# A change to a kernel

A Trainium2 kernel in raw Bass. Each change is traced through the code before it is run; then its result is given, and at the end why.

## The inputs

From the reference program:

~~~python
kernel_name = 'mk_recurrent_d2_jaxref_r4_d6d27f'
~~~

The reference program's inputs, by name, type and shape:

~~~text
L0_attn_x: float32 [4, 1024, 256]
L0_attn_proj_mat: float32 [16, 128]
L0_attn_wq: float32 [256, 256]
L0_attn_bq: float32 [256]
L0_attn_wk: float32 [256, 256]
L0_attn_bk: float32 [256]
L0_attn_wv: float32 [256, 256]
L0_attn_bv: float32 [256]
L0_attn_wo: float32 [256, 256]
L0_attn_bo: float32 [256]
L0_attn_ln1_g: float32 [256]
L0_attn_ln1_b: float32 [256]
L0_attn_w1: float32 [256, 1024]
L0_attn_b1: float32 [1024]
L0_attn_w2: float32 [1024, 256]
L0_attn_b2: float32 [256]
L0_attn_ln2_g: float32 [256]
L0_attn_ln2_b: float32 [256]
L0_ffn_W_r: float32 [256, 256]
L0_ffn_W_k: float32 [256, 256]
L0_ffn_W_v: float32 [256, 256]
L0_ffn_mu_r: float32 [256]
L0_ffn_mu_k: float32 [256]
L1_attn_W_in: float32 [1024, 256]
L1_attn_conv_w: float32 [512, 4]
L1_attn_conv_b: float32 [512]
L1_attn_W_xproj: float32 [48, 512]
L1_attn_W_dt: float32 [512, 16]
L1_attn_b_dt: float32 [512]
L1_attn_A_log: float32 [512, 16]
L1_attn_D_skip: float32 [512]
L1_attn_W_out: float32 [256, 512]
L1_ffn_gate_W: float32 [256, 8]
L1_ffn_gate_b: float32 [8]
L1_ffn_W1: float32 [8, 256, 512]
L1_ffn_b1: float32 [8, 512]
L1_ffn_W2: float32 [8, 512, 256]
L1_ffn_b2: float32 [8, 256]
L1_ffn_ln_gamma: float32 [256]
L1_ffn_ln_beta: float32 [256]
~~~

## The kernel

This version passes the check below. Parts that the changes do not touch are left out, as marked.

~~~python
import numpy as np
from contextlib import ExitStack
import concourse.bass as bass
from concourse import mybir
F32 = mybir.dt.float32
BF16 = mybir.dt.bfloat16
I32 = mybir.dt.int32
ALU = mybir.AluOpType
ACT = mybir.ActivationFunctionType
AX = mybir.AxisListType
B, L, D = 4, 1024, 256
P = 128
# ... lines 13 to 44 left out
def sequence():
    seq = [(0, j) for j in PRE]
    for b in range(B):
        seq += [(b, j) for j in body()]
        n = [(b + 1, j) for j in PRE] if b + 1 < B else []
        if not n:
            seq += [(b, ("mx", m)) for m in range(2 * KD)]
# ... lines 52 to 56 left out
def phase_a(nc, g):
# ... lines 58 to 63 left out
    with ctx:
        def sb(name, shape, dt=F32):
            return ctx.enter_context(nc.sbuf_tensor(name, shape, dt))
        def sem(name):
            return ctx.enter_context(nc.semaphore(name))
# ... lines 69 to 114 left out
        aw_in = sem("w_in"); id_in = sem("ident_in"); c_in = sem("cols_in"); a_in = sem("attention_w_in"); p_in = sem("p_in")
        vb_ok = sem("v_bias_ok"); xb_ok = sem("x_bias_ok"); sb_ok = sem("s_bias_ok")
        r_ok = sem("r_ok"); vv_ok = sem("vv_ok"); gl_ok = sem("gl_ok"); mx_ok = sem("mx_ok")
        proj_in = sem("proj_in"); proj_split = sem("proj_split"); prep = sem("prep")
        xin_in = sem("xin_in"); xres_in = sem("xres_in"); stored = sem("stored")
        full = [sem(f"full{i}") for i in range(3)]
        dve = sem("dve_chain")
        xn_ok = sem("xn_ok"); x2_ok = sem("x2_ok"); xh_ok = sem("xh_ok"); s1_ok = sem("s1_ok")
        tr_ok = sem("tr_ok"); hi_ok = sem("hi_ok"); r1_ok = sem("r1_ok"); mid_ok = sem("mid_ok"); lo_ok = sem("lo_ok")
        part_out = [sem(f"part_out{i}") for i in range(2)]; st_in = [sem(f"stack_in{i}") for i in range(2)]
        v_ok = sem("v_ok")
        turns_a = sem("turns_by_act"); turns_v = sem("turns_by_dve"); rr_ok = sem("rr_ok"); ra_ok = sem("ra_ok")
        feat_ok = sem("feat_ok"); feat_used = sem("feat_used")
        kv_ok = sem("kv_ok"); kvs_ok = sem("kvs_ok"); kv_turned = sem("kv_turned"); at_ok = sem("at_ok")
        h_ok = sem("h_ok"); mix_ok = sem("mix_ok"); part_ok = sem("mix_parts"); th_ok = sem("th_ok")
        kr_ok = sem("kr_ok"); kact_ok = sem("kact_ok"); out_ok = sem("out_ok"); g_ok = sem("g_ok")
        x1_ok = sem("x1_ok"); xnT_ok = sem("xnT_ok"); lg_ok = sem("lg_ok")
# ... lines 132 to 153 left out
        for m in range(2 * KD):
            READ["mx", m] = (mx_ok, 0, m + 1)
# ... lines 156 to 165 left out
        with nc.Block() as block:
            @block.sync
            def _(sp):
                def load(dst, src, s=aw_in):
                    sp.dma_start(dst, src).then_inc(s, 16)
# ... lines 171 to 204 left out
                def batch(b, last):
# ... lines 206 to 208 left out
                    if not last:
# ... lines 210 to 213 left out
                    if last:
# ... lines 215 to 219 left out
                    if not last:
# ... lines 221 to 226 left out
                    if not last:
# ... lines 228 to 241 left out
            def _(pool):
# ... lines 243 to 249 left out
                def add_bias(t, i, n, ok):
                    nc.gpsimd.tensor_tensor(t, t, bias[:, i:i + 1, :].to_broadcast([P, n, D]), ALU.add).then_inc(ok, 1)
# ... lines 252 to 263 left out
                def mixture(b, i):
                    dst = (xr, xk)[i]
                    for k in range(KD):
                        nc.gpsimd.tensor_scalar(dst[:, k, :], xnT[:, k, 0:L], omu[:, i, k:k + 1], None, ALU.mult).then_inc(part_ok, 1)
                        nc.gpsimd.tensor_scalar(aT[:, k, :], xnT[:, k, 1:L + 1], cols[:, 6 + i, k:k + 1], None, ALU.mult).then_inc(part_ok, 1)
                    for k in range(KD):
                        pool.wait_ge(part_ok, (b * 2 + i) * 2 * KD + 2 * k + 2)
                        nc.gpsimd.tensor_tensor(dst[:, k, :], dst[:, k, :], aT[:, k, :], ALU.add).then_inc(mix_ok, 1)
# ... lines 272 to 291 left out
            def layer_norm_stats(v_, link, src, ready=None):
# ... lines 293 to 302 left out
                v_.tensor_scalar(var, mv[:, :, 1], EPS, None, ALU.add).then_inc(dve, 1)
# ... lines 304 to 306 left out
                v_.tensor_scalar(y.bitcast(I32), h.bitcast(I32), -1.0, RSQRT_SEED, ALU.mult, ALU.add).then_inc(dve, 1)
                link(1)
                for _ in range(3):
# ... lines 310 to 313 left out
                    v_.scalar_tensor_tensor(y, y2, 1.5, y, ALU.add, ALU.mult).then_inc(dve, 1)
                    link(1)
            def normalise(v_, dst, src, ok):
                for t in range(TB):
                    v_.tensor_scalar(dst[:, t, :], src[:, t, :], mv[:, t, 0:1], rs[:, 1, t:t + 1],
                                     ALU.subtract, ALU.mult).then_inc(ok, 1)
            @block.vector
            def _(dv):
                v_ = nc.vector
                def prepare():
                    dv.wait_ge(c_in, 16 * 8)
                    v_.tensor_scalar(omu[:, :, :], cols[:, 6:8, :], -1.0, 1.0, ALU.mult, ALU.add).then_inc(proj_split, 1)
# ... lines 326 to 347 left out
                def remainder(b, q):
# ... lines 349 to 353 left out
                    v_.scalar_tensor_tensor(fc[:, q % 3, :], slot(b, name, m)[:, :], cols[:, "qk".index(name), m:m + 1], parts[:, q % 2, 0, :],
                                            ALU.add, ALU.subtract).then_inc(r1_ok, 1)
                def batch(b, last):
# ... lines 357 to 360 left out
                    def whole_turns(s):
# ... lines 362 to 365 left out
                        v_.tensor_scalar(fs[:, s % NF_, :], slot(b, *job)[:, :], ROUND, None, ALU.add).then_inc(turns_v, 1)
# ... lines 367 to 405 left out
                    def attended(t):
                        if t % 4 == 0:
                            i = t // 4
                            wait_full(dv, b, "wo", i)
                            v_.tensor_tensor(four(s1, i), slot(b, "wo", i)[:, :], four(xn, i), ALU.add).then_inc(s1_ok, 1)
# ... lines 411 to 415 left out
                    for i in range(2):
                        dv.wait_ge(vv_ok, b * 2 + i + 1)
                        v_.scalar_tensor_tensor(four(v, i), four(v, i), 1.0, xr[:, i, :], ALU.add, ALU.mult).then_inc(out_ok, 1)
                    if not last:
# ... lines 420 to 423 left out
                    for c in range(NC_):
                        wait_full(dv, b, "w2", c)
                        v_.tensor_tensor(four(s1, c), slot(b, "w2", c)[:, :], four(s1, c), ALU.add).then_inc(s1_ok, 1)
# ... lines 427 to 432 left out
                    v_.tensor_tensor(s1[:, :, :], s1[:, :, :], xres[:, :, :], ALU.add).then_inc(x1_ok, 1)
                    dv.wait_ge(x1_ok, b + 1)
                    if not last:
# ... lines 436 to 439 left out
                    if not last:
# ... lines 441 to 445 left out
                    assert n[0] == (DVE_LINKS if last else DVE_LINKS + 2 * LN_LINKS)
# ... lines 447 to 458 left out
            def _(ac):
                A = nc.scalar.activation
                four = lambda ap, i: ap[:, 4 * i:4 * i + 4, :].rearrange("p t d -> p (t d)")
                def copy_transposed(b, name, c, dst, ok, **scale):
                    wait_full(ac, b, name, c)
                    for k in range(KD):
                        i = A(dst(k), slot(b, name, c)[:, k * CH:(k + 1) * CH], ACT.Identity, **{n: f(k) for n, f in scale.items()})
# ... lines 466 to 510 left out
                def batch(b, last):
# ... lines 512 to 547 left out
                    if last:
                        for m in range(2 * KD):
                            wait_full(ac, b, "mx", m)
                            A(xi4[:, m, 3:3 + L], slot(b, "mx", m)[:, :], ACT.Identity).then_inc(mx_ok, 1)
# ... lines 552 to 559 left out
            def _(pe):
# ... lines 561 to 633 left out
                def batch(b, last):
# ... lines 635 to 738 left out
                    if last:
                        pe.wait_ge(g["m_in_ok"], 16)
                        pe.wait_ge(g["m_x_in"], 16)
                        for m in range(2 * KD):
                            by_channel(b, ("mx", m), w_in, xT)
# ... lines 744 to 752 left out
KI = DI // P
STEPS = KI * NS
NBB, NCB, NH, NU = 3, 4, 3, KI + 1
# ... lines 756 to 812 left out
GROUP = 3
# ... lines 814 to 816 left out
NR, NF, LAG, NX = 6, 9, 6, 8
FINISH = [[n - LAG] if n >= LAG - 1 else [] for n in range(NTILE)]
FINISH[NTILE - 2] = [NTILE - 8, NTILE - 7]
FINISH[NTILE - 1] = [NTILE - 6, NTILE - 5, NTILE - 4]
def phase_me(nc, g):
    AT = half_jobs()
    with ExitStack() as ctx:
        def sb(name, shape, dt=F32):
            return ctx.enter_context(nc.sbuf_tensor(name, shape, dt))
        def sem(name):
            return ctx.enter_context(nc.semaphore(name))
# ... lines 828 to 834 left out
            v = v if dt is F32 else v.bitcast(dt)
            if len(shape) == 2:
                return v.rearrange("p (a b) -> p a b", b=shape[1])
            if len(shape) == 3:
                return v.rearrange("p (a b c) -> p a b c", b=shape[1], c=shape[2])
            return v
        w_in = part(early, 0, [KD, 2 * DI])
        xT = part(early, 2 * L, [KD, L])
        tapd = part(early, 4 * L, [KI, DC, P])
        sig = part(early, 6 * L, [2, L])
        cb = part(rows, 0, [NCB, L])
        bb = part(rows, NCB * L, [NBB, L])
        soft = part(rows, 7 * L, [L])
        h = part(late, 0, [NH, L])
        pr = part(late, 3 * L, [NH, L])
        dB = part(late, 6 * L, [2, L])
        dt = part(late, 8 * L, [2, L])
        w_bc, w_dt, acol, taps, vecs, one, ident = (g[n] for n in ("w_bc", "w_dt", "acol", "taps", "vecs", "one", "ident_m"))
        w_out = sb("mw_out", [P, KI, D])
        dus = sb("dus", [P, L])
        xi = sb("m_xi", [P, 2, DC - 1 + L])
        zu = sb("m_zu", [P, NU, 2, L])
        zs, u = zu[:, :, 0, :], zu[:, :, 1, :]
        yT = sb("m_yT", [P, KI, L])
        bc = sb("m_bc", [2 * NS, L])
        dr = sb("m_dr", [2 * DR, L])
        so = sb("m_so", [P, TB, D])
        pos = sb("pos", [P, 2, NT], I32)
        ent = sb("ent", [P, 2, NT, 4], I32)
        texp = sb("texp", [P, 2, NTILE], I32)
        ext = sb("ext", [P, 2, NTILE, 4], I32)
        gamma = sb("gamma", [P, 2, D])
        b1c = sb("e_b1c", [P, E * HE // P])
        taken = [0]
        def table(shape, dt=F32):
            at = taken[0]
            taken[0] += int(np.prod(shape))
            assert taken[0] <= 8 * L
            return part(late, at, shape, dt)
        eidx_i = table([NT, E], I32); eidx = table([NT, E]); jidx_i = table([NTILE, E], I32); jidx = table([NTILE, E])
        keep = table([E, NT]); one8 = table([E]); m8 = table([NT]); ex = table([NT, E])
        srt = table([NT, 8]); srti = table([NT, 8], mybir.dt.uint32); idf = table([NT, 2])
        oh = table([NT, E]); tot = table([E, NT]); inc = table([E, NT]); a8 = table([NT, E]); cnt = table([4, E])
        jge = table([NTILE, E]); jf = table([NTILE]); posf = table([NT])
        tri = table([P]); ones = table([P]); ipad = table([NTILE, 4], I32)
        e_w1 = part(early, 0, [KD, E * HE])
        e_w2 = [xi[:, :, :].rearrange("p m t -> p (m t)")[:, 0:E * D]] + [zu[:, k, :, :].rearrange("p a t -> p (a t)") for k in (1, 2, 3)]
        b2 = zu[:, 4, :, :].rearrange("p a t -> p (a t)")
        f = part(rows, 0, [NF, D])
        mx = part(rows, NF * D, [NX, 2 * D])
        at_e = [0]
        def tile(shape):
            at = at_e[0]
            at_e[0] += int(np.prod(shape))
            assert at_e[0] <= 8 * L
            return part(late, at, shape)
        rest = tile([NR - 2, 2 * D]); out1 = tile([3, 2 * D])
        first = part(late, 8 * L, [2, 2 * D])
        row = lambda n: first[:, n % NR, :] if n % NR < 2 else rest[:, n % NR - 2, :]
        xsT = tile([2, KD * P]); ws = tile([2, KD * HE]); hT = tile([2, HE])
        st = sb("st_e", [P, 2, GROUP, 6]); mv = sb("mv_e", [P, 2, GROUP, 2]); rs = sb("rs_e", [P, 4, GROUP]); spare = sb("spare_e", [P, 1])
        Q = [ctx.enter_context(nc.psum_tensor(f"m_Q{i}", [P, 2, CH], F32)) for i in range(4)]
        pT1, pM2a, pM2b, pT2 = Q
        product = lambda q: (pM2a, pM2b)[q // 2 % 2][:, q % 2, 0:D]
        dA, du, _, Y = (q[:, :, :].rearrange("p a b -> p (a b)") for q in Q)
        X = [Q[2][:, i, :] for i in range(2)]
        R0, R1 = Q[3][:, 0, :], Q[3][:, 1, :]
        w_ok, in_ok, x_in = (g[n] for n in ("m_w_in", "m_in_ok", "m_x_in"))
        wo_in = sem("m_wo_in"); skip_ok = sem("m_skip_ok"); dus_ok = sem("m_dus_ok"); prep = sem("m_prep"); diag_ok = sem("m_diag"); a_ok = sem("m_a_ok")
        bc_st = sem("m_bc_stored"); stored = sem("m_stored")
        b_in = [sem(f"m_b_in{i}") for i in range(NBB)]
        c_in = [sem(f"m_c_in{i}") for i in range(NCB)]
        x_full = sem("m_x_full"); x_read = sem("m_x_read")
        sig_ok = sem("m_sig_ok"); silu_ok = sem("m_silu_ok"); soft_ok = sem("m_soft_ok"); dt_ok = sem("m_dt_ok"); du_ok = sem("m_du_ok")
        dA_ok = sem("m_dA_ok"); dB_ok = sem("m_dB_ok")
        h_ok = sem("m_h_ok"); pr_ok = sem("m_pr_ok"); y_full = sem("m_y_full"); yg_ok = sem("m_yg_ok")
        cst = sem("e_const"); rt = sem("e_route"); rt_pe = sem("e_route_pe"); rt_act = sem("e_route_act"); rt_ok = sem("e_route_ok")
        pads = sem("e_pads"); sc = sem("e_scattered"); ext_in = sem("e_ext_in");
        e_in = sem("e_small_in"); w1_in = sem("e_w1_in"); w2_in = sem("e_w2_in"); b2_in = sem("e_b2_in")
        r_in = [sem(f"e_row_in{i}") for i in range(NR)]; mx_in = [sem(f"e_mx_in{i}") for i in range(NX)]
# ... lines 915 to 921 stand in the diff
        turns_of = [len(range(i, NTILE, NR)) for i in range(NR)]
        one_hot_at = []
        with nc.Block() as block:
            @block.sync
            def _(sp):
                sp.dma_start(w_out[:, :, :], g["W_outT"].rearrange("(k p) n -> p k n", p=P)).then_inc(wo_in, 16)
                with nc.allow_non_contiguous_dma(reason="small weights, once"):
                    sp.dma_start(b1c[:, :], g["e_b1"].rearrange("e (k p) -> p (e k)", p=P)).then_inc(e_in, 16)
                for i, n in enumerate(("ln_gamma", "ln_beta")):
                    sp.dma_start(gamma[:, i, :], g[n].rearrange("(a n) -> a n", a=1).to_broadcast([P, D])).then_inc(e_in, 16)
                sp.wait_ge(pads, 1)
                with nc.allow_non_contiguous_dma(reason="16 bytes a row"):
                    for r in range(2):
                        sp.dma_start(g[f"ext{r}_s"].rearrange("(t p) w -> p t w", p=P), ipad).then_inc(pads, 16)
                def store_rows(b):
                    sp.wait_ge(x_read, AT[b, "bc", 0, 1] + 1)
                    sp.dma_start(g["bc_s"][b], bc[:, :]).then_inc(bc_st, 16)
                    sp.wait_ge(bc_st, 16 * (b + 1))
                def next_input(b):
                    sp.wait_ge(x_full, AT[b - 1, "z", 3, 1] + 1)
                    sp.dma_start(xT[:, :, :], g["xn1T_s"][b]).then_inc(x_in, 16)
                def store_out(b):
                    sp.wait_ge(x_read, AT[b, "out", 0, 3] + 1)
                    sp.dma_start(g["mx_s"][b * L:(b + 1) * L, 0:D].rearrange("(t p) d -> p t d", p=P), so[:, :, :]).then_inc(stored, 16)
                def rows_in(b, i):
                    n = b * STEPS + i
                    row = lambda j: g["bc_s"][b, j:j + 1, :].to_broadcast([P, L])
                    if n >= NBB:
                        sp.wait_ge(dB_ok, n - NBB + 1)
                    sp.dma_start(bb[:, n % NBB, :], row(i % NS)).then_inc(b_in[n % NBB], 16)
                    if n >= NCB:
                        sp.wait_ge(pr_ok, n - NCB + 1)
                    sp.dma_start(cb[:, n % NCB, :], row(NS + i % NS)).then_inc(c_in[n % NCB], 16)
                def expert_weights(i):
                    if i in LOAD_W1:
                        e = LOAD_W1.index(i)
                        if e == 0:
                            sp.wait_ge(silu_ok, B * NQT)
                        sp.dma_start(e_w1[:, :, e * HE:(e + 1) * HE], g["e_W1"][e].rearrange("(k p) n -> p k n", p=P)).then_inc(w1_in, 16)
                    if i in LOAD_W2:
                        k = LOAD_W2.index(i)
                        if k == 0:
                            sp.wait_ge(x_full, AT[B - 1, "conv", 3, 1] + 1)
                        else:
                            sp.wait_ge(yg_ok, (B - 1) * KI + k - 1)
                        sp.dma_start(e_w2[k].rearrange("p (e n) -> p e n", e=E), g["e_W2"][:, k * P:(k + 1) * P, :].rearrange("e p n -> p e n")).then_inc(w2_in, 16)
                    if i == LOAD_B2:
                        sp.wait_ge(yg_ok, B * KI - 1)
                        sp.dma_start(b2[:, :], g["e_b2"].rearrange("e n -> (e n)").rearrange("(a n) -> a n", a=1).to_broadcast([P, E * D])).then_inc(b2_in, 16)
                store_rows(0)
                for b in range(B):
                    for i in range(STEPS):
                        rows_in(b, i)
                        if i == (4 if b else 11) and b + 1 < B:
                            next_input(b + 1)
                        if i == 20 and b:
                            store_out(b - 1)
                        if i == 8 and b == B - 1:
                            sp.wait_ge(sc, 64 * 16)
                            with nc.allow_non_contiguous_dma(reason="16 bytes a row"):
                                for r in range(2):
                                    sp.dma_start(ext[:, r, :, :], g[f"ext{r}_s"].rearrange("(t p) w -> p t w", p=P)).then_inc(ext_in, 16)
                        if b == B - 1:
                            expert_weights(i)
                        if i == STEPS - 4 and b + 1 < B:
                            store_rows(b + 1)
                store_out(B - 1)
                for n in range(NTILE):
                    sp.wait_ge(row_ok, 2 * n + 2)
                    sp.dma_start(g["r1_s"][n * P:(n + 1) * P, :], out1[:, n % 3, :]).then_inc(r1_out[n % 3], 16)
                for i in range(NF):
                    sp.wait_ge(og_out[i], 16 * len(range(i, NTILE, NF)))
            @block.gpsimd
            def _(pool):
                nc.gpsimd.memset(xi4[:, :, 0:DC - 1], 0.0).then_inc(prep, 1)
                nc.gpsimd.memset(xi[:, :, 0:DC - 1], 0.0).then_inc(prep, 1)
                nc.gpsimd.memset(dr[:, :], 1.0).then_inc(prep, 1)
                nc.gpsimd.memset(ipad[:, :, :], 0).then_inc(cst, 1)
                pool.wait_ge(cst, 1)
                nc.gpsimd.iota(ipad[:, :, 2], pattern=[[P, NTILE]], base=B * L, channel_multiplier=1).then_inc(pads, 1)
# ... lines 1002 to 1013 left out
                def silu(b, kind, m):
                    q = tile_at(b, kind, m)
                    dst = (u if kind == "conv" else zs)[:, (b * KI + m) % NU, :]
                    pool.wait_ge(sig_ok, 3 * q + 3)
                    nc.gpsimd.tensor_tensor(dst, dst, sig[:, q % 2, :], ALU.mult).then_inc(silu_ok, 1)
                def rate(t):
                    pool.wait_ge(soft_ok, 2 * t + 2)
                    nc.gpsimd.tensor_tensor(dt[:, t % 2, :], dt[:, t % 2, :], soft[:, :], ALU.add).then_inc(dt_ok, 1)
# ... lines 1022 to 1028 left out
                    pool.wait_ge(c_in[n % NCB], 16 * (n // NCB) + 16)
                    if n >= NH:
                        pool.wait_ge(y_full, n - NH + 1)
                    pool.wait_ge(h_ok, n + 1)
                    nc.gpsimd.tensor_tensor(pr[:, n % NH, :], h[:, n % NH, :], cb[:, n % NCB, :], ALU.mult).then_inc(pr_ok, 1)
                def besides(b, m, s):
                    more = b + 1 < B
                    t = b * KI + m
                    if m == 0:
                        if s == 1 and b:
                            silu(b, "z", 3)
                        elif s == 8:
                            rate(t + 1)
                        elif not b and s in (6, 12, 15):
                            silu(0, "z", (6, 12, 15).index(s))
                    elif m == 1:
                        if s == 2 and not b:
                            silu(0, "z", 3)
                        elif s == 9:
                            rate(t + 1)
                        elif s == 11 and more:
                            silu(b + 1, "conv", 0)
                        elif s == 14 and more:
                            silu(b + 1, "z", 0)
                    elif m == 2:
                        if s == 1 and more:
                            silu(b + 1, "conv", 1)
                        elif s == 4 and more:
                            silu(b + 1, "z", 1)
                        elif s == 12:
                            rate(t + 1)
                        elif s == 14 and more:
                            silu(b + 1, "conv", 2)
                    elif more:
                        if s == 2:
                            silu(b + 1, "conv", 3)
                        elif s == 5:
                            silu(b + 1, "z", 2)
                        elif s == 12:
                            rate(t + 1)
                for m in range(KI):
                    silu(0, "conv", m)
                pool.wait_ge(rt_ok, 1)
                pool.wait_ge(pads, 33)
                def enter(i):
                    r, t = divmod(i, NT)
                    nc.gpsimd.indirect_dma_start(g[f"ext{r}_s"], bass.IndirectOffsetOnAxis(ap=pos[:, r, t:t + 1], axis=0),
                                                 ent[:, r, t, :], None).then_inc(sc, 16)
                def index(r, n, i):
                    return bass.IndirectOffsetOnAxis(ap=ext[:, r, n, i:i + 1], axis=0)
                def first_rows(n):
                    nc.gpsimd.indirect_dma_start(row(n)[:, 0:D], None, g["xn1_s"].rearrange("b n d -> (b n) d"), index(0, n, 0)).then_inc(r_in[n % NR], 16)
                for b in range(B):
                    for i in range(STEPS):
                        times_c(b, i)
                        if b in (1, 2) and i % 2:
                            enter(((b - 1) * STEPS + i) // 2)
                        besides(b, i // NS, i % NS)
                        t = b * KI + i // NS
                        if i % NS == DRIVE[i // NS] and t + 1 < B * KI:
                            drive(t + 1)
                        if b == B - 1 and i == STEPS - 8:
                            pool.wait_ge(ext_in, 32)
                            pool.wait_ge(dA_ok, (B * KI - 1) * NS)
                            first_rows(0)
                            first_rows(1)
                pool.wait_ge(yg_ok, B * KI)
                for n in range(2, NTILE):
                    if n >= NR:
                        pool.wait_ge(t1, n - NR + 1)
                        pool.wait_ge(row_ok, 2 * (n - NR) + 2)
                    first_rows(n)
                for i in range(3):
                    pool.wait_ge(r1_out[i], 16 * len(range(i, NTILE, 3)))
                pool.wait_ge(row_ok, 2 * NTILE)
                pool.wait_ge(stored, 16 * B)
                def second_rows(n):
                    if n >= NR:
                        pool.wait_ge(t1, NTILE + n - NR + 1)
                        pool.wait_ge(m2c, NTILE + n - NR + 1)
# ... lines 1109 to 1118 stand in the diff
                        second_rows(n)
                    if 0 <= n - LAG + 2 < NTILE:
                        last_rows(n - LAG + 2)
                    if n >= 2 * LAG:
                        finished(n - 2 * LAG)
            @block.scalar
            def _(ac):
                A = nc.scalar.activation
                ac.wait_ge(w_ok, 16 * g["loads"])
                ac.wait_ge(prep, 3)
                nc.scalar.preload_act_table_set("natural_log_exp_and_others")
                A(acol[:, :, :], acol[:, :, :], ACT.Exp).then_inc(a_ok, 1)
                ac.wait_ge(a_ok, 2)
                def driven(t):
                    if t:
                        ac.wait_ge(dus_ok, t)
                    else:
                        ac.wait_ge(du_ok, 1)
                def evacuate(b, kind, m, c):
                    at = AT[b, kind, m, c]
                    t = b * KI + m
                    ac.wait_ge(x_full, at + 1)
                    src = X[at % 2]
                    if kind == "x":
                        if m >= 2 or b:
                            ac.wait_ge(x_full, AT[b - (m < 2), "conv", (m - 2) % KI, 1] + 1)
                        A(xi[:, m % 2, DC - 1 + c * CH:DC - 1 + (c + 1) * CH], src[:, :], ACT.Identity).then_inc(x_read, 1)
                    elif kind == "conv":
                        if t >= NU:
                            ac.wait_ge(skip_ok, t - NU + 1)
                            driven(t - NU)
                        A(half(u[:, t % NU, :], c), src[:, :], ACT.Identity, bias=vecs[:, 0, m:m + 1]).then_inc(x_read, 1)
                    elif kind == "z":
                        if t >= NU:
                            ac.wait_ge(yg_ok, t - NU + 1)
                        A(half(zs[:, t % NU, :], c), src[:, :], ACT.Identity).then_inc(x_read, 1)
                    elif kind == "bc":
                        if b:
                            ac.wait_ge(bc_st, 16 * b)
                        A(half(dr[0:DR, :], c), src[2 * NS:2 * NS + DR, :], ACT.Identity)
                        A(half(bc[:, :], c), src[0:2 * NS, :], ACT.Identity).then_inc(x_read, 1)
                    elif kind == "dt":
                        if t:
                            ac.wait_ge(dt_ok, t)
                        if t >= 2:
                            driven(t - 2)
                            ac.wait_ge(dA_ok, (t - 1) * NS)
                        A(half(dt[:, t % 2, :], c), src[:, :], ACT.Relu)
                        A(half(soft[:, :], c), src[:, :], ACT.Abs).then_inc(x_read, 1)
                    else:
                        if b:
                            ac.wait_ge(stored, 16 * b)
                        A(so[:, 2 * c:2 * c + 2, :].rearrange("p t d -> p (t d)"), src[:, :], ACT.Identity).then_inc(x_read, 1)
                def sigmoid(b, kind, m, link):
                    q = tile_at(b, kind, m)
                    t = b * KI + m
                    v = sig[:, q % 2, :]
                    if link == 0:
                        ac.wait_ge(x_read, AT[b, kind, m, 1] + 1)
                        if q >= 2:
                            ac.wait_ge(silu_ok, q - 1)
                        A(v, (u if kind == "conv" else zs)[:, t % NU, :], ACT.Exp, scale=-1.0).then_inc(sig_ok, 1)
                    elif link == 1:
                        ac.wait_ge(sig_ok, 3 * q + 1)
                        A(v, v, ACT.Ln, bias=one[:, :]).then_inc(sig_ok, 1)
                    else:
                        ac.wait_ge(sig_ok, 3 * q + 2)
                        A(v, v, ACT.Exp, scale=-1.0).then_inc(sig_ok, 1)
                def softplus(t, link):
                    if link == 0:
                        ac.wait_ge(x_read, AT[t // KI, "dt", t % KI, 1] + 1)
                        A(soft[:, :], soft[:, :], ACT.Exp, scale=-1.0).then_inc(soft_ok, 1)
                    else:
                        ac.wait_ge(soft_ok, 2 * t + 1)
                        A(soft[:, :], soft[:, :], ACT.Ln, bias=one[:, :]).then_inc(soft_ok, 1)
                def decay(b, i):
                    n = b * STEPS + i
                    m = i // NS
                    ac.wait_ge(dt_ok, b * KI + m + 1)
                    if n:
                        ac.wait_ge(h_ok, n)
                    A(dA[:, :], dt[:, (b * KI + m) % 2, :], ACT.Exp, scale=acol[:, m, i % NS:i % NS + 1]).then_inc(dA_ok, 1)
                def drive_out(t):
                    ac.wait_ge(dus_ok, t)
                    ac.wait_ge(dB_ok, t * NS)
                    A(du[:, :], dus[:, :], ACT.Identity).then_inc(du_ok, 1)
                def skip_term(t):
                    if t:
# ... lines 1207 to 1375 left out
                def silu(n):
                    ac.wait_ge(fn, n + 1)
                    A(f[:, n % NF, :], f[:, n % NF, :], ACT.Silu).then_inc(sl, 1)
# ... lines 1379 to 1393 left out
            def _(dv):
# ... lines 1395 to 1413 left out
                def route():
                    dv.wait_ge(rt_act, 1)
                    step(v_.tensor_reduce(m8, ex, AX.X, ALU.add))
# ... lines 1417 to 1430 left out
                    for r in range(2):
# ... lines 1432 to 1439 left out
                        step(v_.tensor_tensor_scan(flat(inc), flat(keep), flat(tot), 0.0, ALU.mult, ALU.add))
                        step(v_.tensor_tensor(tot, inc, tot, ALU.subtract))
                        step(v_.tensor_scalar(cnt[:, 0, :], inc[:, :, NT - 1], 1.0 / P, (P / 2 - 0.5) / P, ALU.mult, ALU.add))
                        step(v_.tensor_scalar(cnt[:, 0, :], cnt[:, 0, :], ROUND, ROUND, ALU.add, ALU.subtract))
                        step(v_.tensor_tensor_scan(cnt[:, 1, :], one8, cnt[:, 0, :], 0.0, ALU.mult, ALU.add))
                        step(v_.tensor_tensor(cnt[:, 2, :], cnt[:, 1, :], cnt[:, 0, :], ALU.subtract))
                        step(v_.tensor_scalar(cnt[:, 2, :], cnt[:, 2, :], float(P), None, ALU.mult))
                        step(v_.tensor_tensor(a8, R0[:, 0:NT * E].rearrange("p (t e) -> p t e", e=E), tot.rearrange("p e t -> p t e"), ALU.add))
                        step(v_.tensor_tensor(a8, a8, over_t(cnt[:, 2, :], NT), ALU.add))
                        step(v_.tensor_tensor(a8, a8, oh, ALU.mult))
                        step(v_.tensor_reduce(posf, a8, AX.X, ALU.add))
                        step(v_.tensor_copy(pos[:, r, :], posf))
                        step(v_.tensor_tensor(jge, jidx, over_t(cnt[:, 1, :], NTILE), ALU.is_ge))
                        step(v_.tensor_reduce(jf, jge, AX.X, ALU.add))
                        step(v_.tensor_scalar(jf, jf, float(E - 1), None, ALU.min))
                        step(v_.tensor_copy(texp[:, r, :], jf))
                    v_.memset(rs[:, 0, 0:1], 0.0).then_inc(rt_ok, 1)
                def times_b(n):
                    t = n // NS
                    dv.wait_ge(b_in[n % NBB], 16 * (n // NBB) + 16)
                    dv.wait_ge(du_ok, t + 1)
                    if n >= 2:
                        dv.wait_ge(h_ok, n - 1)
                    v_.tensor_tensor(dB[:, n % 2, :], du[:, :], bb[:, n % NBB, :], ALU.mult).then_inc(dB_ok, 1)
                def scan(n):
                    dv.wait_ge(dA_ok, n + 1)
                    dv.wait_ge(dB_ok, n + 1)
                    if n >= NH:
                        dv.wait_ge(pr_ok, n - NH + 1)
                    v_.tensor_tensor_scan(h[:, n % NH, :], dA[:, :], dB[:, n % 2, :], 0.0, ALU.mult, ALU.add).then_inc(h_ok, 1)
                def gate(t):
                    dv.wait_ge(y_full, (t + 1) * NS)
                    dv.wait_ge(silu_ok, tile_at(t // KI, "z", t % KI) + 1)
                    if t >= KI:
                        dv.wait_ge(x_full, AT[t // KI - 1, "out", 0, 3] + 1)
                    v_.tensor_tensor(yT[:, t % KI, :], zs[:, t % NU, :], Y[:, :], ALU.mult).then_inc(yg_ok, 1)
                route()
                dv.wait_ge(soft_ok, 2)
                v_.tensor_tensor(dt[:, 0, :], dt[:, 0, :], soft[:, :], ALU.add).then_inc(dt_ok, 1)
                dv.wait_ge(dt_ok, 1)
                dv.wait_ge(silu_ok, tile_at(0, "conv", 0) + 1)
                v_.tensor_tensor(du[:, :], dt[:, 0, :], u[:, 0, :], ALU.mult).then_inc(du_ok, 1)
                times_b(0)
                for n in range(B * STEPS):
                    scan(n)
                    if n + 1 < B * STEPS:
                        times_b(n + 1)
                    if n >= NS and n % NS == 1:
                        gate(n // NS - 1)
                gate(B * KI - 1)
                dv.wait_ge(x_read, AT[B - 1, "part", 0, 3] + 1)
                for c in range(4):
                    at = AT[B - 1, "out", 0, c]
                    dv.wait_ge(x_full, at + 1)
                    v = so[:, 2 * c:2 * c + 2, :].rearrange("p t d -> p (t d)")
                    v_.tensor_tensor(v, X[at % 2], v, ALU.add).then_inc(x_read, 1)
                def boost(n):
                    dv.wait_ge(m2, n + 1)
                    if n >= 3:
                        dv.wait_ge(r1_out[n % 3], 16 * (n // 3))
                    w = ext[:, 0, n, 3:4].bitcast(F32)
                    if n == 0:
                        dv.wait_ge(b2_in, 16)
                    e = dv.value_load(texp[0:1, 0, n:n + 1], min_val=0, max_val=E - 1)
                    m = out1[:, n % 3, D:]
                    v_.tensor_tensor(m, product(n), b2[:, bass.ds(e * D, D)], ALU.add).then_inc(m2c, 1)
                    dv.wait_ge(m2c, n + 1)
                    v_.scalar_tensor_tensor(out1[:, n % 3, 0:D], m, 0.5, row(n)[:, 0:D], ALU.mult, ALU.add).then_inc(row_ok, 1)
                    v_.scalar_tensor_tensor(m, m, w, row(n)[:, 0:D], ALU.mult, ALU.add).then_inc(row_ok, 1)
                c = [0]
                def link(ins):
                    ins.then_inc(ln, 1)
                    c[0] += 1
                    dv.wait_ge(ln, c[0])
                def fuse(n):
                    if n >= NF:
                        dv.wait_ge(og_out[n % NF], 16 * (n // NF))
                    w = ext[:, 1, n, 3:4].bitcast(F32)
                    e = dv.value_load(texp[0:1, 1, n:n + 1], min_val=0, max_val=E - 1)
                    dv.wait_ge(r_in[n % NR], 16 * (turns_of[n % NR] + n // NR + 1))
                    link(v_.scalar_tensor_tensor(row(n)[:, D:], b2[:, bass.ds(e * D, D)], w, row(n)[:, D:], ALU.mult, ALU.add))
                    dv.wait_ge(m2, NTILE + n + 1)
                    dst = f[:, n % NF, :]
                    v_.scalar_tensor_tensor(dst, product(NTILE + n), w, row(n)[:, D:], ALU.mult, ALU.add).then_inc(m2c, 1)
                    dv.wait_ge(m2c, NTILE + n + 1)
                    link(v_.bn_stats(st[:, n // 3 % 2, n % 3, :], dst))
                    link(v_.bn_aggr(mv[:, n // 3 % 2, n % 3, :], st[:, n // 3 % 2, n % 3, :]))
                def normalise(q):
                    var, y, y2 = (rs[:, i, :] for i in range(3))
# ... lines 1529 to 1535 stand in the diff
                    for i in range(GROUP):
                        dst = f[:, (q * GROUP + i) % NF, :]
                        v_.scalar_tensor_tensor(dst, dst, mv[:, q % 2, i, 0:1], gamma[:, 0, :], ALU.subtract, ALU.mult).then_inc(ln, 1)
                    c[0] += GROUP
                    dv.wait_ge(ln, c[0])
                    for i in range(GROUP):
                        dst = f[:, (q * GROUP + i) % NF, :]
                        v_.scalar_tensor_tensor(dst, dst, y[:, i:i + 1], gamma[:, 1, :], ALU.mult, ALU.add).then_inc(fn, 1)
                def finish(n):
                    dv.wait_ge(sl, n + 1)
# ... lines 1546 to 1553 stand in the diff
                    fuse(n)
                    for i in FINISH[n]:
                        if i >= 0:
                            finish(i)
                    if n % GROUP == GROUP - 1:
                        normalise(n // GROUP)
                for n in range(NTILE - GROUP, NTILE):
                    finish(n)
            @block.tensor
            def _(pe):
                mm = nc.tensor.matmul
                pe.wait_ge(w_ok, 16 * g["loads"])
                pe.wait_ge(in_ok, 16)
                done = [0]
                def half_job(b, kind, m, c, piece=0):
                    at = AT[b, kind, m, c]
                    dst = X[at % 2]
                    if piece == 0 and at >= 2:
                        pe.wait_ge(x_read, at - 1)
                    if kind in ("x", "z"):
                        pe.wait_ge(x_in, b * 16 + 16)
                        for k in range(KD):
                            ins = mm(dst[:, :], w_in[:, k, (m + KI * (kind == "z")) * P:(m + KI * (kind == "z") + 1) * P],
                                     half(xT[:, k, :], c), start=(k == 0), stop=(k == KD - 1))
                    elif kind == "conv":
                        src = xi[:, m % 2, :] if b else xi4[:, m, :]
                        if b:
                            pe.wait_ge(x_read, AT[b, "x", m, c] + 1)
                        else:
                            pe.wait_ge(prep, 1)
                            pe.wait_ge(diag_ok, (m + 1) * DC)
                        for k in range(2 * piece, 2 * piece + 2):
                            ins = mm(dst[:, :], tapd[:, m, k, :], src[:, c * CH + k:c * CH + k + CH],
                                     start=(k == 0), stop=(k == DC - 1), skip_group_check=True)
                    elif kind == "bc":
                        pe.wait_ge(silu_ok, tile_at(b, "conv", 3) + 1)
                        for k in range(2 * piece, 2 * piece + 2):
                            ins = mm(dst[0:2 * NS + DR, :], w_bc[:, k, :], half(u[:, (b * KI + k) % NU, :], c),
                                     start=(k == 0), stop=(k == KI - 1), skip_group_check=True)
                    elif kind == "dt":
                        pe.wait_ge(x_read, AT[b, "bc", 0, c] + 1)
                        ins = mm(dst[:, :], w_dt[:, m * P:(m + 1) * P], half(dr[0:DR + 1, :], c), start=True, stop=True)
                    else:
                        some = range(KI - 1) if kind == "part" else (KI - 1,) if b == B - 1 else range(KI)
                        pe.wait_ge(yg_ok, b * KI + some[-1] + 1)
                        if b == 0:
                            pe.wait_ge(wo_in, 16)
                        for k in some:
                            ins = mm(dst[:, piece * D:(piece + 1) * D], yT[:, k, (2 * c + piece) * P:(2 * c + piece + 1) * P], w_out[:, k, :],
                                     start=(k == some[0]), stop=(k == some[-1]), skip_group_check=True)
                    if piece == PIECES[kind] - 1:
                        assert at == done[0]
                        done[0] += 1
                        ins.then_inc(x_full, 1)
                def first_rows():
                    for k in range(KI):
                        pe.wait_ge(silu_ok, tile_at(0, "conv", k) + 1)
                        for c in range(NC_):
                            at = AT[0, "bc", 0, c]
                            if k == 0:
                                pe.wait_ge(x_read, at - 1)
                            ins = mm(X[at % 2][0:2 * NS + DR, :], w_bc[:, k, :], half(u[:, k, :], c),
                                     start=(k == 0), stop=(k == KI - 1), skip_group_check=True)
                            if k == KI - 1:
                                assert at == done[0]
                                done[0] += 1
                                ins.then_inc(x_full, 1)
                def add_state(n):
                    pe.wait_ge(pr_ok, n + 1)
                    if n % NS == 0:
                        pe.wait_ge(skip_ok, n // NS + 1)
                    for c in range(NC_):
                        ins = mm(half(Y, c), ident[:, :], half(pr[:, n % NH, :], c),
                                 start=False, stop=(n % NS == NS - 1), skip_group_check=True)
                    ins.then_inc(y_full, 1)
                def count(r):
                    pe.wait_ge(cst, 13)
                    pe.wait_ge(rt, one_hot_at[r])
                    twice = oh.rearrange("p t e -> p (t e)").unsqueeze(1).to_broadcast([P, 2, NT * E])
                    mm(R0.rearrange("p (a n) -> p a n", a=2), tri[:, :], twice, start=True, stop=True).then_inc(rt_pe, 1)
# ... lines 1634 to 1706 left out
def scan_weights(nc, g, sp):
    matrix = lambda ap: ap.rearrange("(k p) n -> p k n", p=P)
    with nc.allow_non_contiguous_dma(reason="small weights, once"):
# ... lines 1710 to 1714 left out
        for dst, src in pairs:
            sp.dma_start(dst, src).then_inc(g["m_w_in"], 16)
# ... lines 1717 to 1758 left out
~~~

## The check

Each version is built for the chip and then run in the instruction-level simulator with its race detector on. The run must end, and the outputs must be finite and agree with the reference within bounds. A version can fail by a data race, a semaphore race, a deadlock, NaN or inf, wrong values, a read of memory that it has not written, or a refusal by the build. The simulator fills memory that was never written with NaN and refuses most reads of bytes that still belong to an earlier tile.

## Change 1, to the kernel above

~~~diff
--- before.py
+++ after.py
@@ -915,7 +915,7 @@
         t1 = sem("e_t1"); t1c = sem("e_t1c"); picked = sem("e_picked")
         t2 = sem("e_t2"); t2c = sem("e_t2c"); m2 = sem("e_m2"); m2c = sem("e_m2c")
         row_ok = sem("e_row_ok"); r1_out = [sem(f"e_r1_out{i}") for i in range(3)]
-        ln = sem("e_ln"); fn = sem("e_fn"); sl = sem("e_silu"); fin = sem("e_fin"); og_out = [sem(f"e_og_out{i}") for i in range(NF)]; f_out = sem("e_out")
+        ln = sem("e_ln"); fn = sem("e_fn"); sl = sem("e_silu"); fin = sem("e_fin"); last = sem("e_last"); og_out = [sem(f"e_og_out{i}") for i in range(NF)]; f_out = sem("e_out")
         def tile_at(b, kind, m):
             return b * NQT + (TILES if b else TILES0).index((kind, m))
         half = lambda ap, c: ap[:, c * CH:(c + 1) * CH]
@@ -1109,10 +1109,12 @@
                     nc.gpsimd.indirect_dma_start(row(n), None, g["r1_s"], index(1, n, 0)).then_inc(r_in[n % NR], 16)
                 def last_rows(n):
                     if n >= NX:
-                        pool.wait_ge(fin, 2 * (n - NX) + 2)
+                        pool.wait_ge(last, n - NX + 1)
                     nc.gpsimd.indirect_dma_start(mx[:, n % NX, :], None, g["mx_s"], index(1, n, 1)).then_inc(mx_in[n % NX], 16)
                 def finished(n):
-                    pool.wait_ge(fin, 2 * n + 2)
+                    pool.wait_ge(fin, n + 1)
+                    nc.gpsimd.tensor_tensor(f[:, n % NF, :], f[:, n % NF, :], mx[:, n % NX, D:], ALU.add).then_inc(last, 1)
+                    pool.wait_ge(last, n + 1)
                     nc.gpsimd.indirect_dma_start(g["out"].rearrange("b n d -> (b n) d"), index(1, n, 2), f[:, n % NF, :], None, bounds_check=B * L - 1, oob_is_err=False).then_inc(og_out[n % NF], 16)
                 for n in range(NTILE + 2 * LAG):
                     if n < NTILE:
@@ -1529,7 +1531,7 @@
                     link(v_.tensor_scalar(var, mv[:, q % 2, :, 1], EPS, None, ALU.add))
                     link(v_.tensor_scalar(y2.bitcast(I32), var.bitcast(I32), 1, None, ALU.logical_shift_right))
                     link(v_.tensor_scalar(y.bitcast(I32), y2.bitcast(I32), -1.0, RSQRT_SEED, ALU.mult, ALU.add))
-                    for _ in range(4):
+                    for _ in range(3):
                         link(v_.tensor_tensor(y2, y, y, ALU.mult))
                         link(v_.scalar_tensor_tensor(y2, y2, -0.5, var, ALU.mult, ALU.mult))
                         link(v_.scalar_tensor_tensor(y, y2, 1.5, y, ALU.add, ALU.mult))
@@ -1546,8 +1548,6 @@
                     dv.wait_ge(mx_in[n % NX], 16 * (n // NX) + 16)
                     dst = f[:, n % NF, :]
                     v_.tensor_tensor(dst, dst, mx[:, n % NX, 0:D], ALU.mult).then_inc(fin, 1)
-                    dv.wait_ge(fin, 2 * n + 1)
-                    v_.tensor_tensor(dst, dst, mx[:, n % NX, D:], ALU.add).then_inc(fin, 1)
                 for n in range(NTILE):
                     boost(n)
                 for n in range(NTILE):
~~~

### Trace

1. Hunks in order.
- A semaphore `last` ("e_last") is created beside `fin` in `phase_me`.
- Pool: `last_rows(n)` now waits `last >= n - NX + 1` in place of `fin >= 2 * (n - NX) + 2`. `finished(n)` waits `fin >= n + 1`, adds `mx[:, n % NX, D:]` into `f[:, n % NF, :]` with `last` +1, waits `last >= n + 1`, then scatters.
- Vector: the loop of `normalise` goes from 4 passes to 3, touching `rs` and `ln`.
- Vector: `finish(n)` loses its wait on `fin` and the add, so `fin` rises by 1 a tile.

2. The new name. The printed `sem(...)` calls of `phase_me`, lists included, come to roughly 80. The Trainium skill gives 256 hardware semaphores per NeuronCore, of which some are reserved, and the phase's own `ExitStack` scopes these. One more leaves ample room. The printed waits on `fin` are all in the changed lines, and the new thresholds match one increment per tile.

3. Are the operands of the new add legal? `f` and `mx` are both `part(rows, ...)`, SBUF and F32, with D = 256 columns each: `mx[:, s, D:]` spans 256 to 511 of a 2 * D row. The Trainium skill forbids PSUM operands on GPSIMD; neither operand is in PSUM. The add is legal.

4. Are the bytes ready for the add? `finish(n)` waits `sl >= n + 1` and `mx_in[n % NX] >= 16 * (n // NX) + 16` before the multiply. Pool waits `fin >= n + 1`, which follows the completion of multiply n. So `f` and the whole `mx` row are written before the add reads them. The scatter waits `last >= n + 1`, so it reads the finished sum. The data order inside `finished` holds.

5. The Newton loop. Each pass calls `link` three times, and `link` advances `c[0]` with each increment, so `ln` thresholds follow automatically. The values: the seed is the integer-shift estimate, and `layer_norm_stats` in `phase_a` also uses `for _ in range(3)`. Three quadratic passes take a seed error of a few percent to about fp32 rounding. No value fault appears.

6. Reuse of `mx` slots: does `last_rows(n)` wait for something that can arrive? The Pool loop is `for n in range(NTILE + 2 * LAG)`, with `second_rows(n)`, then `last_rows(n - LAG + 2)`, then `if n >= 2 * LAG: finished(n - 2 * LAG)`. The constants are `NR, NF, LAG, NX = 6, 9, 6, 8`.
- Trip 4: `last_rows(0)`, with 0 < 8, has no wait.
- Trip 11: `last_rows(7)`, no wait; 11 < 12, so no `finished`.
- Trip 12: `last_rows(8)` has 8 >= NX and waits `last >= 8 - 8 + 1 = 1`. After it, in the same trip, stands `finished(0)`.

7. Who raises `last`? The only increment is `.then_inc(last, 1)` in `finished`, on the Pool queue itself. The first such add belongs to `finished(0)`, issued after the wait of `last_rows(8)` in trip 12. The value is 0 there, and no other engine touches `last`. The Pool sequencer runs its own instruction stream in program order (the Trainium skill gives each engine its own stream and program counter), so the wait stands in front of its only source.

8. Does trip 12 get that far? The guard needs 8 < NTILE. `enter` covers `r, t = divmod(i, NT)` with 64 scatters over two tables, so NT = 32 tiles of tokens; `NTILE` must hold at least those rows, well above 8. `second_rows(12)` waits on `t1` and `m2c` for tile 6 of the second round, which the Vector and Tensor work supply without any later Pool step, as before. Trip 12 is reached.

9. The general case: at trip i `last_rows(i - 4)` needs `last >= i - 11`, while earlier trips supply only tiles 0 to i - 13, a value of i - 12. It is always one short from trip 12 onward. The earlier form waited `fin >= 2` at trip 12, which `finish(0)` on Vector raised without Pool.

10. What follows the stall: `mx_in[0]` never reaches 32, scatter 0 is never issued, Vector later halts in `finish(8)` on `mx_in[0] >= 32`, and the sync engine's closing wait on `og_out` never ends.

11. Weighing: steps 2 to 5 close, while the self-wait on the Pool queue in trip 12 is certain on every schedule and comes before the first new add runs. The forecast is a deadlock.

Verdict before the run: it deadlocks (chance of passing: 2 in 100).

### Result

The version deadlocked.

~~~text
DeadlockException: Deadlock detected!
simulate(): machine quiescent with 5 timeline(s) still parked — deadlock:
  Core 0: PL waits for an instruction of its own.
  Core 0: PL is stuck at I-9305 (RegisterMove, just before kernel.py:1113): e_last (Sem229) is 0 and must be >= 1. PL I-9308 (TensorTensor, kernel.py:1116) would add 1, but comes 2 instructions after this wait, on the same engine; 38 more instructions would add to it.
  Core 0: SP is stuck at I-7641 (EventSemaphore, just after kernel.py:991): e_og_out0 (Sem230) is 0 and must be >= 80. PL I-9312 (DMACopy, kernel.py:1118) would add 16, but comes 4 instructions after I-9305, where PL is stuck; 4 more instructions would add to it.
  Core 0: ACT is stuck at I-14492 (EventSemaphore, just before kernel.py:1359): e_t1 (Sem214) is 52 and must be >= 53. PE I-25265 (Matmult, kernel.py:1664) would add 1, but comes 2 instructions after I-25263, where PE is stuck; 25 more instructions would add to it.
  Core 0: DVE is stuck at I-19675 (TensorLoad, kernel.py:1520): e_og_out0 (Sem230) is 0 and must be >= 16. PL I-9312 (DMACopy, kernel.py:1118) would add 16, but comes 4 instructions after I-9305, where PL is stuck; 4 more instructions would add to it.
  Core 0: PE is stuck at I-25263 (EventSemaphore, just before kernel.py:1664): e_row_in1 (Sem201) is 144 and must be >= 160. PL I-9317 (DMACopy, kernel.py:1109) would add 16, but comes 7 instructions after I-9305, where PL is stuck; 4 more instructions would add to it.
~~~

## Trying a fix

Steps 6, 7 and 9 found this. `e_last` is 0 and must be >= 1 at I-9305, the wait of `last_rows(8)`; I-9308, the add of `finished(0)`, stands behind it on PL. The trip must issue `finished` first, since it supplies exactly the missing count.

~~~diff
--- before.py
+++ after.py
@@ -1120,8 +1120,8 @@
                     if n < NTILE:
                         second_rows(n)
+                    if n >= 2 * LAG:
+                        finished(n - 2 * LAG)
                     if 0 <= n - LAG + 2 < NTILE:
                         last_rows(n - LAG + 2)
-                    if n >= 2 * LAG:
-                        finished(n - 2 * LAG)
             @block.scalar
             def _(ac):
~~~

At trip n, `finished(n - 12)` brings `last` to n - 11, which `last_rows(n - 4)` then requires. `finished(0)` needs only `finish(0)`, which follows `fuse(6)` and uses `mx_in[0]` from trip 4, so no new cycle appears. The `mx` slot is refilled after both its readers. The remaining risks are the third-pass precision and a race in code that never ran; both look small. Chance of passing: 93 in 100.

The patched version passed the check.

The run confirms the order of calls and, within the check's bounds, three Newton passes; the patched version was not run on a chip. The patch cures the fault and keeps the whole change. It adds little order: from trip 12 the refill is issued behind the add and scatter of `finished`, whose own wait on `last` already supplies the count, so the wait in `last_rows` no longer holds anything back.

## Why change 1 failed

A queue cannot pass a wait whose increments all stand later on it; this follows from the code and the message. The same order of calls stood in the passing kernel, where it was protected because `fin >= 2 * (n - NX) + 2` was raised by Vector's `finish`. A chip would hang too (not run): the debugging page of the Trainium skill names unsatisfiable semaphore waits as a cause of hangs.

The trace in hindsight. The forecast was right, and steps 6, 7 and 9 decided it.

Step 10 is false in "Vector later halts in `finish(8)` on `mx_in[0] >= 32`". Vector halts earlier, in `fuse(9)`, on `og_out[0] >= 16`. `finish(8)` would follow `fuse(14)`.

Step 8 left `NTILE` open. The message fixes it: `e_last` has 1 + 38 increments, so 39, and `og_out0 >= 80` agrees with five tiles in that slot.

Step 5 rested on the unprinted `RSQRT_SEED` for its seed error; the patched version keeps three passes, which settles that doubt within the check's bounds. It also keeps the new add and semaphore, which bears out steps 2 to 4 in the simulator.

To carry over. When a change moves the work that frees a ring slot onto the engine that also refills the slot, run the first reuse by hand and check that the freeing instruction precedes the refill's wait on that queue.
